# A change to a kernel

A Trainium2 kernel in raw Bass. Each change is traced through the code before it is run; then its result is given, and at the end why.

## The inputs

From the reference program:

~~~python
kernel_name = 'mk_adaln_ffn_d2_seqx_r4_9d0da3'
~~~

The reference program's inputs, by name, type and shape:

~~~text
x: float32 [64, 64, 1024]
cond_128: float32 [64, 128]
fside_S_0: float32 [64]
L0_cond_W0: float32 [128, 128]
L0_cond_b0: float32 [128]
L0_cond_W1: float32 [128, 128]
L0_cond_b1: float32 [128]
L0_cond_W2: float32 [128, 8]
L0_cond_b2: float32 [8]
L0_cond_weight: float32 [8, 64, 64, 1]
L0_cond_bias_k: float32 [8, 64]
L0_ffn_weight: float32 [1024, 1024]
L0_ffn_lora_A: float32 [8, 1024, 16]
L0_ffn_lora_B: float32 [8, 16, 1024]
L0_ffn_gw1: float32 [32, 1024]
L0_ffn_gb1: float32 [32]
L0_ffn_ln_gamma: float32 [32]
L0_ffn_ln_beta: float32 [32]
L0_ffn_gw2: float32 [8, 32]
L0_ffn_gb2: float32 [8]
L1_cond_weight: float32 [64, 16, 9]
L1_cond_c_weight: float32 [64, 128]
L1_ffn_W: float32 [1024, 1024]
L1_ffn_b: float32 [1024]
L1_ffn_Wq: float32 [256, 1024]
L1_ffn_Wk: float32 [256, 1024]
L1_ffn_A: float32 [8, 16, 1024]
L1_ffn_Bm: float32 [8, 1024, 16]
~~~

## The kernel

This version passes the check below. Parts that the changes do not touch are left out, as marked.

~~~python
from contextlib import ExitStack
import numpy as np
import concourse.bass as bass
from concourse import mybir
P = 128
B, C, D = 64, 64, 1024
J = D // P
TILES = B * C // P
E, R = 8, 16
ER = E * R
HG = 32
GRP, GC = 4, 16
TAPS, PAD = 9, 4
KATT, HID, EMB = 8, 128, 128
CAPACITY = int(3.0 * B * C / E)
ALPHA0 = 1.0 / R
LN_EPS = 1e-05
DK = 32
SCALE1 = float(1.0 / np.sqrt(DK))
OUT0 = HG + ER + D
BANK0 = 396
QK = E * DK
BANKS1 = [(0, 320), (320, 640), (640, 1152), (1152, 1664)]
OUT1 = 1664
ROW = ER + D
TMP0, Y0 = HG, HG + ER
END = HG + ROW
AHEAD, XB = 3, 4
SPLIT = BANK0 - HG
COLS0 = [BANK0, BANK0, OUT0 - 2 * BANK0]
S = J
W = P + 1
WS = 3 * P // 2
BG = 2 * GRP
ALU = mybir.AluOpType
ACT = mybir.ActivationFunctionType
# ... lines 37 to 39 left out
X = mybir.AxisListType.X
def program(nc, a, out):
    with ExitStack() as ctx:
        def sb(name, shape, dt=F32):
            return ctx.enter_context(nc.sbuf_tensor(name, shape, dt))
        def psum(name, shape):
            return ctx.enter_context(nc.psum_tensor(name, shape, F32))
        def sem(name):
            return ctx.enter_context(nc.semaphore(name))
        def pair(name):
            return [sem(f"{name}0"), sem(f"{name}1")]
        spill = nc.dram_tensor("spill", (B * C, ROW), F32, kind="Internal").ap()
        cond_rows = nc.dram_tensor("cond_rows", (B, C), F32, kind="Internal").ap()
        x1_round = nc.dram_tensor("x1_round", (2, 2, P, D // 2), F32, kind="Internal").ap()
        def f32(ap):
            return ap.bitcast(F32)
        def positions(u, h):
            return x1_round[u, h].rearrange("(b c) (s i) -> (c s) b i", c=GC, i=P)
        weights = sb("weights", [P, J * OUT1 * 2], F32R)
        w0 = weights[:, 0:3 * J * 2 * BANK0].rearrange("p (k j s n) -> p k j s n", k=3, j=J, s=2)
        w1 = weights[:, :].rearrange("p (j s n) -> p j s n", j=J, s=2)
        lhs_h = sb("lhs_h", [P, 2, J, P], F32R)
        lhs_l = sb("lhs_l", [P, 2, J, P], F32R)
# ... lines 63 to 72 left out
        xo = sb("xo", [P, 2, D])
# ... lines 74 to 81 left out
        lb0_h, lb0_l, lb1_h, lb1_l = (lora_b[:, k * D:(k + 1) * D] for k in range(4))
# ... lines 83 to 125 left out
        hw_h, hw_l = hw_hl[:, 0:P], hw_hl[:, P:2 * P]
# ... lines 127 to 130 left out
        def set_halves(part_of, h, w):
            n = part_of * 6 + h * 3 + w
            return [sets[n][:, 0:P], sets[n][:, P:2 * P]] if n < len(sets) else last_set
# ... lines 134 to 141 left out
        def by_batch(t):
            return isinstance(t, int) and t < 2
        def run_of(t, part_of, b, g):
            g0, flat = [r for r in runs01[t][part_of, b] if r[0] <= g][-1]
            return flat[:, (g - g0) * WS:(g - g0 + 1) * WS]
        def stationary(t, part_of, h, g, w):
            if by_batch(t):
                return run_of(t, part_of, h, g)[:, 64 * w:64 * w + P]
            return set_halves(part_of, h, w)[g]
        def z_blocks(w):
            return z[:, :, :].rearrange("p (b g) w -> p b g w", b=2)[:, :, :, w:w + P - 1:2]
        def tokens_of(t, tokens, h):
            if by_batch(t):
                return tokens[:, :, 64 * h:64 * h + 64]
            return tokens[:, :, :].rearrange("p j (b t) -> p j b t", b=2)[:, :, :, 32 * h:32 * h + 32]
        ps = psum("ps", [P, 8, 512])
        BY0, BM0, BC = (4, 5, 7), (1, 2, 3), (0, 6)
        BM_END = (4, 6)
        BP0, BP1, BQ = (0, 1), (2, 3), (4, 5, 6, 7)
# ... lines 161 to 167 left out
        CPACK = 754
# ... lines 169 to 189 left out
        def banks(name):
            return [sem(f"{name}_{k}") for k in range(3)]
# ... lines 192 to 195 left out
        counted, counts_pe = sem("counted"), sem("counts_pe")
        passed_dve, passed_sp, passed_pool = sem("passed_dve"), sem("passed_sp"), sem("passed_pool")
        passed_act = sem("passed_act")
        tables = sem("tables")
        link_s = sem("dve_link")
        row_in, tmp_in = pair("row_in"), sem("tmp_in")
        gexp, tmpw_ready = sem("gexp"), sem("tmpw_ready")
        tw_t, tw_hi, tw_lo = sem("tw_t"), sem("tw_hi"), sem("tw_lo")
        lora0, x1_ready, xb_ready = sem("lora0"), sem("x1_ready"), sem("xb_ready")
        x1_out, z_in = pair("x1_out"), sem("z_in")
        blank = sem("blank")
        z_hi, z_lo = sem("z_hi"), sem("z_lo")
        conv_done, conv_part, conv_read = sem("conv_done"), sem("conv_part"), sem("conv_read")
        cv_hi, cv_lo = sem("cv_hi"), sem("cv_lo")
        q_done, q_copied, k_done, hw_ready = sem("q_done"), sem("q_copied"), sem("k_done"), sem("hw_ready")
        sm_max, sm_exp = sem("sm_max"), sem("sm_exp")
        hw_t, hw_hi, hw_lo = sem("hw_t"), sem("hw_hi"), sem("hw_lo")
        y_done, y_read, stored = sem("y_done"), sem("y_read"), pair("stored")
        last_stored = pair("last_stored")
        def half_x(t, h):
            return xo[:, t, 512 * h:512 * h + 512].rearrange("p (j t) -> p j t", j=4)
        def later(t, n):
            return not isinstance(t, int) or t >= n
        def tiles(eng, body, head=2, tail=2):
            for t in range(head):
                body(t, t % 2, t // 2)
            with eng.Fori(head // 2, (TILES - tail) // 2) as it:
                for u in range(2):
                    body(it * 2 + u, u, it)
            for t in range(TILES - tail, TILES):
                body(t, t % 2, t // 2)
        def periods(eng, body):
            for t in range(8):
                body(t, t % XB, t // 2)
            with eng.Fori(2, 6) as it:
                for b in range(XB):
                    body(it * XB + b, b, it * 2 + b // 2)
            for t in range(24, TILES - AHEAD):
                body(t, t % XB, t // 2)
        def item(t, k):
            return (k - 1) * AHEAD + t - (TILES - AHEAD)
        def is_end(t, k):
            return isinstance(t, int) and t >= TILES - AHEAD and k > 0
        CATCH_UP = 24
        def routed(t):
            return t + 2 if isinstance(t, int) and t > CATCH_UP else t + 1
        def y_slot(t, k):
            if isinstance(t, int) and k == 0 and t in (1, 2):
                return t
            return (1, 2)[item(t, k) % 2] if is_end(t, k) else k
        def slot_before(t, k):
            if isinstance(t, int) and t < 3 and k == 0:
                return None
            if at(t, 0):
                return 0, k
            if is_end(t, k):
                i = item(t, k)
                return (i + 1, TILES - AHEAD - 1) if i < 2 else (1 + (i - 2) // AHEAD, TILES - AHEAD + (i - 2) % AHEAD)
            return k, t - 1
        def mix_bank(t, k):
            return BM_END[item(t, k) % 2] if is_end(t, k) else BM0[k]
        def row_part(t, u, k):
            lo, hi = BANK0 * k, min(BANK0 * k + BANK0, OUT0)
            return row_last[:, lo - BANK0:hi - BANK0] if at(t, TILES - 1) and k > 0 else row[:, u, lo:hi]
        def tw_bank(t):
            if isinstance(t, int) and t < 2:
                return BP1[t]
            return BQ[2] if at(t, 2) else BQ[1]
        def x1_row(t, u):
            return y01[t] if isinstance(t, int) and t < 2 else row[:, u, Y0:END]
        def at(t, n):
            return isinstance(t, int) and t == n
        def before_end(t, n):
            return not isinstance(t, int) or t + n < TILES
# ... lines 270 to 277 left out
        NCH = len(chunks)
# ... lines 279 to 282 left out
        THIRD = N1 + 1
# ... lines 284 to 286 left out
        before = [{8: [0, 1, 2, 3], 9: [4, 5, 6, 7], 11: [8], N0: [9, 11], N0 + 1: [11]}.get(n) or
                  [m for m in range(n) if where[m] == where[n]][-1:] for n in range(NCH)]
        aside = {4: N_LB0, 5: N_CONV, 6: N_LB1, 7: N1}
        def low_of(n):
            mine = [len(parts_of(m)) for m in range(n + 1) if (m in by_pool) == (n in by_pool)]
            return (stage_lo_pool if n in by_pool else stage_lo), sum(mine)
        def highs(n):
            return sum(len(parts_of(m)) for m in range(n + 1))
        def parts_of(n):
            src, hi, lo = chunks[n]
            if n != THIRD:
                return [(src, staged(n), hi, lo)]
            ends = [0, D, D + C * KATT, OUT1]
            free = [xo[:, 0, :], consts[:, 0:C * KATT], attc[:, :, :].rearrange("p t k -> p (t k)")]
            return [(src[:, a0:a1], to[:, 0:a1 - a0], hi[:, a0:a1], lo[:, a0:a1])
                    for a0, a1, to in zip(ends, ends[1:], free)]
        def staged(n):
            shape = chunks[n][1].shape[1:]
            size = int(np.prod(shape))
            flat = buffers[where[n]][:, 0:size]
            if len(shape) == 1:
                return flat
            return flat.rearrange("p (k n) -> p k n", k=shape[0]) if len(shape) == 2 else \
                flat.rearrange("p (m g n) -> p m g n", m=shape[0], g=shape[1])
        block = ctx.enter_context(nc.Block())
        @block.sync
        def _(sp):
            def chunk(n):
                for m in before[n]:
                    sp.wait_ge(*low_of(m))
                for src, to, _, _ in parts_of(n):
                    sp.dma_start(to, src).then_inc(stage_in[where[n]], 16)
            def load_xt(t, u):
                sp.dma_start(xo[:, u, :], a["xt"][bass.ts(t, P), :]).then_inc(xt_in[u], 16)
            def load_xr0(t, u):
                sp.dma_start(row[:, u, 0:BANK0], a["xr"][bass.ts(t, P), 0:BANK0]).then_inc(xr0_in[u], 16)
            def load_xr12(t, u):
                dst = row_last[:, :] if at(t, TILES - 1) else row[:, u, BANK0:OUT0]
                landed = last_in if at(t, TILES - 1) else xr12_in[u]
                sp.dma_start(dst, a["xr"][bass.ts(t, P), BANK0:OUT0]).then_inc(landed, 16)
            def spill0(t, u):
                sp.dma_start(spill[bass.ts(t, P), 0:SPLIT], row[:, u, HG:BANK0]).then_inc(spilled0[u], 16)
            def spill12(t, u):
                src = row_last[:, :] if at(t, TILES - 1) else row[:, u, BANK0:OUT0]
                sp.dma_start(spill[bass.ts(t, P), SPLIT:ROW], src).then_inc(spilled12[u], 16)
            def load_bias(t, u):
                src = cond_rows.rearrange("b o -> (b o)")[bass.ts(t, P)]
                sp.dma_start(bias_in[:, u, :], src.unsqueeze(0).to_broadcast([P, P])).then_inc(bias_ld[u], 16)
            sp.dma_start(xo[:, 0, 0:512], a["xt"][0:P, 0:512]).then_inc(first_in, 16)
            for n in range(4):
                chunk(n)
            sp.dma_start(xo[:, 0, 512:D], a["xt"][0:P, 512:D]).then_inc(xt_in[0], 16)
            for n in range(4, 8):
                chunk(n)
            sp.dma_start(cbuf[:, 0:CPACK], a["cpack"]).then_inc(cond_in, 16)
            sp.dma_start(xo[:, 1, 0:512], a["xt"][P:2 * P, 0:512]).then_inc(second_in, 16)
            sp.dma_start(xo[:, 1, 512:D], a["xt"][P:2 * P, 512:D]).then_inc(xt_in[1], 16)
            sp.wait_ge(x_lo, 1)
            load_xt(2, 0)
# ... lines 346 to 371 left out
            def counts(*values):
                return [v if isinstance(v, int) else sp.snap(v) for v in values]
            def x1_store(t, u):
                ready = counts(t * 2 + 1, t * 2 + 2)
                src = x1_row(t, u)
                if later(t, 2):
                    loaded_before, = counts(t * 32 - 32)
                    sp.wait_ge(z_in, loaded_before)
                    sp.sem_inc(passed_sp, 1)
                for h in range(2):
                    sp.wait_ge(x1_ready, ready[h])
                    q = slice(512 * h, 512 * h + 512)
                    sp.dma_start(x1_round[u, h], src[:, q]).then_inc(x1_out[h], 16)
            def z_load(t, u):
                out_done, split_before = counts(t * 16 + 16, t * 24)
                if at(t, 0):
                    sp.wait_ge(blank, 1)
                if later(t, 1):
                    sp.wait_ge(z_hi, split_before)
                    sp.wait_ge(z_lo, split_before)
                    sp.sem_inc(passed_sp, 1)
                for h in range(2):
                    sp.wait_ge(x1_out[h], out_done)
                    sp.sem_inc(passed_sp, 1)
                    w = 1 - h
                    sp.dma_start(z[64 * h:64 * h + 64, :, w:w + P], positions(u, h)).then_inc(z_in, 16)
# ... lines 398 to 423 left out
            def load_row(t, u):
                sp.dma_start(row[:, u, HG:END], spill[bass.ts(t, P), :]).then_inc(row_in[u], 16)
            periods(sp, phase_a)
            first_end = TILES - AHEAD
# ... lines 428 to 465 left out
            def next_row(t, u):
                added, left = counts(t * 2 - 2, t * 16 - 16)
                sp.wait_ge(xb_ready, added)
                for h in range(2):
                    sp.wait_ge(x1_out[h], left)
                    sp.sem_inc(passed_sp, 1)
                load_row(t, u)
            def next_bias(t, u):
                read_before, = counts(t * 8 - 8)
                sp.wait_ge(conv_read, read_before)
                sp.sem_inc(passed_sp, 1)
                load_bias(t, u)
            def phase_b(t, u, it):
                if before_end(t, 2):
                    next_bias(t + 2, u)
                    x1_store(t + 2, u)
                if before_end(t, 3):
                    next_row(t + 3, 1 - u)
                if before_end(t, 2):
                    z_load(t + 2, u)
                if at(t, TILES - 1):
                    for h in range(2):
                        sp.wait_ge(y_read, t * 2 + h + 1)
                        q = slice(512 * h, 512 * h + 512)
                        sp.dma_start(out[bass.ts(t, P), q], xo[:, u, q]).then_inc(last_stored[h], 16)
                    return
                twice, = counts(t * 2 + 2)
                sp.wait_ge(y_read, twice)
                sp.sem_inc(passed_sp, 1)
                sp.dma_start(out[bass.ts(t, P), :], xo[:, u, :]).then_inc(stored[u], 16)
            tiles(sp, phase_b, tail=4)
            for u in range(2):
                sp.wait_ge(stored[u], (TILES // 2 - u) * 16)
                sp.wait_ge(last_stored[u], 16)
        @block.gpsimd
        def _(pool):
            pool.memset(f32(ones[:, :]), 1.0).then_inc(zeroed, 1)
            pool.memset(eps[:, :], LN_EPS).then_inc(zeroed, 1)
            pool.memset(f32(mix_hl[:, :, :, :]), 0.0).then_inc(zeroed, 1)
            pool.memset(count[:, :], 0.0).then_inc(zeroed, 1)
            def mix_product(t):
                if later(t, 1):
                    pool.wait_ge(mix_ready, t * 2)
                    pool.sem_inc(passed_pool, 1)
                coef = attc[:, bass.ds(t, 1), :].to_broadcast([P, C, KATT])
                pool.tensor_tensor(mixw[:, :, :], attw[:, :, :], coef, ALU.mult).then_inc(mix_terms, 1)
            def row_init0(t, u, it):
                pool.wait_ge(biased0, t + 1)
                pool.wait_ge(xr0_in[u], it * 16 + 16)
                dst = row[:, u, 0:BANK0]
                pool.tensor_tensor(dst, dst, biased[:, 0:BANK0], ALU.add).then_inc(row_ready0, 1)
            def row_init12(t, u, it):
                pool.wait_ge(biased12, t + 1)
                if at(t, TILES - 1):
                    pool.wait_ge(last_in, 16)
                else:
                    pool.wait_ge(xr12_in[u], it * 16 + 16)
                dst = row_last[:, :] if at(t, TILES - 1) else row[:, u, BANK0:OUT0]
                pool.tensor_tensor(dst, dst, biased[:, BANK0:OUT0], ALU.add).then_inc(row_ready12, 1)
            def split_lo(n):
                pool.wait_ge(stage_hi, highs(n))
                _, hi, lo = chunks[n]
                pool.tensor_tensor(lo, staged(n), f32(hi), ALU.subtract).then_inc(stage_lo_pool, 1)
            pool.wait_ge(consts_in, 16)
            pool.wait_ge(attc_ready, 1)
# ... lines 531 to 534 left out
            def phase_a(t, b, it):
                u = b % 2
                if before_end(t, 4):
                    mix_product(t + 4)
                row_init12(t + 1, 1 - u, it + u)
                if before_end(t, 3):
                    row_init0(t + 3, 1 - u, it + 1 + u)
                if isinstance(t, int) and t in aside:
                    split_lo(aside[t])
                if at(t, 2):
                    pool.memset(z[:, :, :], 0.0).then_inc(blank, 1)
# ... lines 546 to 551 left out
            def phase_b(t, u, it):
                if at(t, 0):
                    pool.wait_ge(*low_of(THIRD))
                if at(t, 1):
                    split_lo(N1 + 4)
                    pool.wait_ge(z_lo, 48)
                    pool.wait_ge(spilled12[1], TILES // 2 * 16)
                pool.wait_ge(x1_ready, t * 2 + 2)
                if later(t, 2):
                    pool.wait_ge(stored[u], it * 16)
                src = x1_row(t, u)
                natural = xo[:, u, :].rearrange("p (i j) -> p j i", j=J)
                for h in range(2):
                    q = slice(512 * h, 512 * h + 512)
                    pool.tensor_tensor(natural[:, PAD * (1 - h):PAD * (1 - h) + J // 2, :],
                                       src[:, q].rearrange("p (s i) -> p s i", i=P),
                                       b1bc[:, q].rearrange("p (s i) -> p s i", i=P), ALU.add).then_inc(xb_ready, 1)
            tiles(pool, phase_b, tail=4)
        @block.scalar
        def _(act):
            def split_hi(n):
# ... lines 573 to 583 left out
                for _, whole_part, hi, _ in parts_of(n):
                    act.activation(hi, whole_part, ACT.Copy).then_inc(stage_hi, 1)
            def x_high(t, b, it):
                act.wait_ge(xt_in[b % 2], it * 16 + 16)
                if later(t, XB):
                    act.wait_ge(main_done[2], t - AHEAD)
                act.activation(x_hl[b][0], xo[:, b % 2, :].rearrange("p (j t) -> p j t", j=J),
                               ACT.Copy).then_inc(x_hi, 1)
            def y_high(t, k):
                act.wait_ge(main_done[k], t + 1)
                previous = slot_before(t, k)
                if previous is not None:
                    act.wait_ge(mix_done[previous[0]], previous[1] + 1)
                slot = y_slot(t, k)
                act.activation(yh[:, slot, 0:COLS0[k]], ps[:, BY0[slot], 0:COLS0[k]], ACT.Copy).then_inc(y_hi[k], 1)
            def bias0_of(t):
                if later(t, 1):
                    act.wait_ge(row_ready0, t)
                    act.sem_inc(passed_act, 1)
                act.activation(biased[:, 0:BANK0], wsum[:, 0:BANK0], ACT.Copy,
                               scale=aggc[:, bass.ds(t, 1)]).then_inc(biased0, 1)
            def bias12_of(t):
                if later(t, 1):
                    act.wait_ge(row_ready12, t)
                    act.sem_inc(passed_act, 1)
                act.activation(biased[:, BANK0:OUT0], wsum[:, BANK0:OUT0], ACT.Copy,
                               scale=aggc[:, bass.ds(t, 1)]).then_inc(biased12, 1)
            def column_sums(k):
                act.wait_ge(wsum_done, k + 1)
                act.activation(wsum[:, BANK0 * k:BANK0 * k + COLS0[k]], ps[:, BM0[k], 0:COLS0[k]],
                               ACT.Copy).then_inc(wsum_ready, 1)
            def root(t):
                act.wait_ge(var_ready, t + 1)
                act.activation(sc[:, 0:1], mv[:, 1:2], ACT.Sqrt, bias=eps[:, 0:1]).then_inc(std_ready, 1)
# ... lines 618 to 646 left out
            for h in range(2):
                q = slice(64 * h, 64 * h + 64)
                pick = ps[q, BC[1], 192:192 + B].rearrange("p (t two) -> p two t", two=2)[:, h, :]
                act.activation(aggc[q, :], pick, ACT.Copy).then_inc(aggc_ready, 1)
            act.wait_ge(wsum_ready, 1)
            act.wait_ge(aggc_ready, 2)
# ... lines 653 to 685 left out
            def tw_high(t):
                act.wait_ge(tw_t, t + 1)
                if later(t, 1):
                    act.wait_ge(lora0, t * 2)
                act.activation(tw_h, ps[:, tw_bank(t), 0:P], ACT.Copy).then_inc(tw_hi, 1)
            def z_high(t):
                if at(t, 0):
                    act.wait_ge(main_done[1], TILES)
                if at(t, 1):
                    act.wait_ge(mix_done[2], TILES)
                act.wait_ge(z_in, t * 32 + 32)
                if later(t, 2):
                    act.wait_ge(conv_done, t * 2)
                for h in range(2):
                    if by_batch(t):
                        for g, flat in runs01[t][0, h]:
                            run = flat.rearrange("p (g w i) -> p w g i", w=3, i=64)
                            n = run.shape[2]
                            for w in range(3):
                                act.activation(run[:, w], z_blocks(w)[:, h, g:g + n], ACT.Copy).then_inc(z_hi, n)
                        continue
                    for w in range(3):
                        act.activation(sets[h * 3 + w].rearrange("p (g b i) -> p b g i", g=2, b=2),
                                       z_blocks(w)[:, :, 2 * h:2 * h + 2], ACT.Copy).then_inc(z_hi, 4)
            def conv_high(t, u):
                for h in range(2):
                    act.wait_ge(conv_read, t * 8 + h * 4 + 4)
                    if h == 0 and later(t, 2):
                        act.wait_ge(y_done, t * 2 - 2)
                    act.activation(tokens_of(t, lhs_h[:, u], h), tokens_of(t, whole, h), ACT.Copy).then_inc(cv_hi, 1)
            def q_copy(t):
                act.wait_ge(q_done, t + 1)
                if later(t, 1):
                    act.wait_ge(hw_ready, t * 2)
                act.activation(qs, ps[:, BQ[0], 0:320], ACT.Copy).then_inc(q_copied, 1)
            def soft_exp(t):
                act.wait_ge(sm_max, t + 1)
                act.activation(e8[:, :], s8[:, :], ACT.Exp, bias=sc[:, 5:6], scale=SCALE1).then_inc(sm_exp, 1)
            def hw_high(t):
                act.wait_ge(hw_t, t + 1)
                if later(t, 1):
                    act.wait_ge(y_done, t * 2)
                act.activation(hw_h, ps[:, BQ[0], 384:512], ACT.Copy).then_inc(hw_hi, 1)
            y_high(TILES - 1, 0)
            bias12_of(TILES - 2)
# ... lines 731 to 747 left out
            conv_high(0, 0)
            y_high(TILES - 1, 2)
            split_hi(N1 + 5)
            z_high(1)
            def phase_b(t, u, it):
                if at(t, 0):
                    split_hi(N1 + 6)
                if before_end(t, 2):
                    tw_high(t + 2)
                if at(t, 0):
                    split_hi(N1 + 7)
                q_copy(t)
                soft_exp(t)
                if before_end(t, 1):
                    conv_high(t + 1, 1 - u)
                hw_high(t)
                if before_end(t, 2):
                    z_high(t + 2)
            tiles(act, phase_b, tail=4)
        @block.vector
        def _(dve):
            links = {"base": 0, "n": 0}
            def restart(base):
                links["base"], links["n"] = base, 0
            def link(ins, alone=False):
                links["n"] += 1
                ins.then_inc(link_s, 1)
                dve.wait_ge(link_s, links["base"] + links["n"])
                if alone:
                    dve.sem_inc(passed_dve, 1)
            def split_lo(n, first=0, count=3):
                dve.wait_ge(stage_hi, highs(n))
                for _, whole_part, hi, lo in parts_of(n)[first:first + count]:
                    dve.tensor_tensor(lo, whole_part, f32(hi), ALU.subtract).then_inc(stage_lo, 1)
            def mix_matrix(t, b):
                if later(t, XB):
                    dve.wait_ge(mix_terms, t - AHEAD)
# ... lines 785 to 796 left out
            def x_low(t, b):
                dve.wait_ge(x_hi, t + 1)
                hi, lo = x_hl[b]
                dve.tensor_tensor(lo, xo[:, b % 2, :].rearrange("p (j t) -> p j t", j=J), f32(hi),
                                  ALU.subtract).then_inc(x_lo, 1)
            def y_low(t, k):
                dve.wait_ge(y_hi[k], t + 1)
                slot, n = y_slot(t, k), COLS0[k]
                dve.tensor_tensor(yl[:, slot, 0:n], ps[:, BY0[slot], 0:n], f32(yh[:, slot, 0:n]),
                                  ALU.subtract).then_inc(y_lo[k], 1)
            def evict(t, u, k):
                dve.wait_ge(mix_done[k], t + 1)
                dve.wait_ge(row_ready0 if k == 0 else row_ready12, t + 1)
                dst = row_part(t, u, k)
                dve.tensor_tensor(dst, ps[:, mix_bank(t, k), 0:dst.shape[1]], dst, ALU.add).then_inc(mix_read[k], 1)
            def route(t, u):
                hg = row[:, u, 0:HG]
# ... lines 814 to 830 left out
                link(dve.tensor_tensor(dv, top[:, 1:2], top[:, 0:1], ALU.subtract))
                dve.tensor_tensor(count[:, :], count[:, :], oh, ALU.add).then_inc(counted, 1)
                dve.wait_ge(counted, t + 1)
            MIX_LINKS, ROUTE_LINKS = 3, 11
            A_LINKS = MIX_LINKS + ROUTE_LINKS
# ... lines 836 to 854 left out
            dve.wait_ge(cond_pe, 3)
            dve.tensor_tensor(lg, ps[0:B, BC[0], 64:64 + KATT], cb2, ALU.add).then_inc(cond_dve, 1)
            dve.wait_ge(cond_dve, 1)
            dve.tensor_reduce(am[:, 0:1], lg, X, ALU.max, negate=True).then_inc(cond_dve, 1)
# ... lines 859 to 867 left out
            dve.tensor_copy(attT, ps[0:KATT, BC[1], 64:64 + B]).then_inc(cond_dve, 1)
            dve.tensor_tensor(ctxo, ps[0:B, BC[1], 128:128 + C], fs_bc, ALU.add).then_inc(cond_dve, 1)
            dve.wait_ge(cond_pe, 6)
            dve.tensor_copy(attc[:, :, :].rearrange("p t k -> p (t k)"),
# ... lines 872 to 892 left out
            A_BASE = 2 + AHEAD * (MIX_LINKS + 1) + 1 + ROUTE_LINKS
            assert links["n"] == A_BASE - 2, links["n"]
            def links_before(t):
                caught_up = isinstance(t, int) and t > CATCH_UP
                return A_BASE + t * A_LINKS + (1 if later(t, 1) else 0) + (ROUTE_LINKS if caught_up else 0)
# ... lines 898 to 941 left out
            def x1_add(t, u):
                base = x1_row(t, u)
                if isinstance(t, int) and t < 2:
                    dve.wait_ge(row_in[t], 16)
                for h in range(2):
                    dve.wait_ge(lora0, t * 2 + h + 1)
                    q = slice(512 * h, 512 * h + 512)
                    dve.tensor_tensor(base[:, q], ps[:, BP0[h], :], base[:, q], ALU.add).then_inc(x1_ready, 1)
            def gates(t, u, it):
                first = isinstance(t, int) and t < 2
                src = tmp01[:, t, :] if first else row[:, u, TMP0:TMP0 + ER]
                wexp = oh_all[:, bass.ds(t, 1), 0:E].rearrange("p a e -> p (a e)")
                if first:
                    dve.wait_ge(tmp_in, 32)
                else:
                    dve.wait_ge(row_in[u], it * 16 + 16)
                if later(t, 1):
                    dve.wait_ge(tw_t, t)
                dve.tensor_tensor(tmpw[:, :, :], src.rearrange("p (e r) -> p e r", e=E),
                                  wexp[:, :, None].to_broadcast([P, E, R]), ALU.mult).then_inc(tmpw_ready, 1)
            def tw_low(t):
                dve.wait_ge(tw_hi, t + 1)
                dve.tensor_tensor(tw_l, ps[:, tw_bank(t), 0:P], f32(tw_h), ALU.subtract).then_inc(tw_lo, 1)
            def z_low(t):
                for h in range(2):
                    if by_batch(t):
                        dve.wait_ge(z_hi, t * 24 + h * 12 + 12)
                        for g, flat in runs01[t][1, h]:
                            if at(t, 0) and g == 3:
                                dve.wait_ge(lora0, 4)
                            run = flat.rearrange("p (g w i) -> p w g i", w=3, i=64)
                            n = run.shape[2]
                            high = [f for g0, f in runs01[t][0, h] if g0 <= g][-1]
                            skip = (g - max(g0 for g0, _ in runs01[t][0, h] if g0 <= g)) * WS
                            high = high[:, skip:skip + n * WS].rearrange("p (g w i) -> p w g i", w=3, i=64)
                            for w in range(3):
                                dve.tensor_tensor(run[:, w], z_blocks(w)[:, h, g:g + n], f32(high[:, w]),
                                                  ALU.subtract).then_inc(z_lo, n)
                        continue
                    for w in range(3):
                        dve.wait_ge(z_hi, t * 24 + h * 12 + w * 4 + 4)
                        n = 6 + h * 3 + w
                        high = sets[h * 3 + w].rearrange("p (g b i) -> p b g i", g=2, b=2)
                        if n < len(sets):
                            dve.tensor_tensor(sets[n].rearrange("p (g b i) -> p b g i", g=2, b=2),
                                              z_blocks(w)[:, :, 2 * h:2 * h + 2], f32(high),
                                              ALU.subtract).then_inc(z_lo, 4)
                            continue
                        for g in range(2):
                            dve.tensor_tensor(last_set[g].rearrange("p (b i) -> p b i", b=2),
                                              z_blocks(w)[:, :, 2 * h + g], f32(high[:, :, g]),
                                              ALU.subtract).then_inc(z_lo, 2)
            def conv_read_low(t, u, it):
                if at(t, 0):
                    for k in range(2):
                        dve.wait_ge(x1_out[k], 16)
                    dve.wait_ge(xb_ready, 2)
                for h in range(2):
                    dve.wait_ge(conv_done, t * 2 + h + 1)
# ... lines 1001 to 1006 left out
                    if by_batch(t):
# ... lines 1008 to 1011 left out
                        dve.tensor_tensor(dst, part0, add[:, :, None, :].to_broadcast([P, GRP, J, GC]),
                                          ALU.add).then_inc(conv_part, 4)
                        dve.wait_ge(conv_part, t * 8 + h * 4 + 4)
                        dve.tensor_tensor(dst, part1, dst, ALU.add).then_inc(conv_read, 4)
                        if at(t, 0) and h == 0:
                            evict(T2, 0, 2)
# ... lines 1018 to 1021 left out
                    for b in range(2):
                        for k in range(2):
                            q, to = slice(64 * b, 64 * b + 64), slice(64 * k, 64 * k + 64)
                            dve.tensor_tensor(where_to[to, b], parts[q, :, k, 0],
                                              add[to, b, :, None, :].to_broadcast([64, 2, J, GC]),
                                              ALU.add).then_inc(conv_part, 1)
                    dve.wait_ge(conv_part, t * 8 + h * 4 + 4)
                    for b in range(2):
                        for k in range(2):
                            q, to = slice(64 * b, 64 * b + 64), slice(64 * k, 64 * k + 64)
                            dve.tensor_tensor(where_to[to, b], parts[q, :, k, 1], where_to[to, b],
                                              ALU.add).then_inc(conv_read, 1)
                for h in range(2):
                    dve.wait_ge(cv_hi, t * 2 + h + 1)
                    dve.tensor_tensor(tokens_of(t, lhs_l[:, u], h), tokens_of(t, whole, h),
                                      f32(tokens_of(t, lhs_h[:, u], h)), ALU.subtract).then_inc(cv_lo, 1)
            y_low(T3, 0)
            evict(T1 - 1, 0, 2)
# ... lines 1040 to 1053 left out
            B_BASE = links_before(TILES - AHEAD) + links["n"]
# ... lines 1055 to 1078 left out
            S_LINKS = 6
# ... lines 1080 to 1086 left out
                link(dve.tensor_reduce(sc[:, 6:7], s8[:, :], X, ALU.max))
                dve.tensor_scalar(sc[:, 5:6], sc[:, 6:7], -SCALE1, None, ALU.mult).then_inc(sm_max, 1)
                dve.wait_ge(sm_exp, t + 1)
                link(dve.tensor_reduce(sc[:, 6:7], e8[:, :], X, ALU.add))
                link(dve.reciprocal(sc[:, 6:7], sc[:, 6:7]))
                link(dve.tensor_scalar(w8[:, :], e8[:, :], sc[:, 6:7], None, ALU.mult))
                if later(t, 1):
                    dve.wait_ge(hw_t, t)
                half = E // 2
                for h, src in ((0, qs[:, QK:QK + 64]), (1, ps[:, BQ[1], QK:QK + 64])):
                    ins = dve.tensor_tensor(hw[:, half * h:half * h + half, :],
                                            src.rearrange("p (e r) -> p e r", e=half),
                                            w8[:, half * h:half * h + half, None].to_broadcast([P, half, R]), ALU.mult)
                    ins.then_inc(hw_ready, 1)
            def hw_low(t):
                dve.wait_ge(hw_hi, t + 1)
                dve.tensor_tensor(hw_l, ps[:, BQ[0], 384:512], f32(hw_h), ALU.subtract).then_inc(hw_lo, 1)
            def y_out(t, u):
                for h in range(2):
                    dve.wait_ge(y_done, t * 2 + h + 1)
                    if h == 0:
                        dve.wait_ge(xb_ready, t * 2 + 2)
                    o = xo[:, u, 512 * h:512 * h + 512]
                    dve.tensor_tensor(o, ps[:, BQ[2 + h], :], o, ALU.add).then_inc(y_read, 1)
            def phase_b(t, u, it):
                if at(t, 0):
                    z_low(1)
                if at(t, 0):
                    split_lo(N1 + 6)
                if before_end(t, 2):
                    tw_low(t + 2)
                if at(t, 0):
                    split_lo(N1 + 7)
                if before_end(t, 2):
                    x1_add(t + 2, u)
                experts(t)
                if before_end(t, 1):
                    conv_read_low(t + 1, 1 - u, it + u)
                hw_low(t)
                if before_end(t, 3):
                    gates(t + 3, 1 - u, it + u + 1)
                if before_end(t, 2):
                    z_low(t + 2)
                y_out(t, u)
            tiles(dve, phase_b, tail=4)
        @block.tensor
        def _(pe):
            def split_product(out_ap, lhs, rhs, first=True, last=True):
                pe.matmul(out_ap, lhs[0], rhs[0], start=first, stop=False, skip_group_check=True)
                pe.matmul(out_ap, lhs[0], rhs[1], start=False, stop=False, skip_group_check=True)
                return pe.matmul(out_ap, lhs[1], rhs[0], start=False, stop=last, skip_group_check=True)
            def keep_warm(n):
                for _ in range(n):
                    pe.matmul(ps[:, BC[1], :], ones[:, :], wide, start=True, stop=True,
                              skip_group_check=True)
            def cond(step):
                if step == 0:
                    pe.wait_ge(cond_in, 16)
                    pe.matmul(ps[:, BC[0], 0:B], cw0, emb_t, start=True, stop=True).then_inc(cond_pe, 1)
                elif step == 1:
                    pe.wait_ge(cond_act, 1)
                    pe.matmul(ps[:, BC[1], 0:B], cw1, h1, start=True, stop=True).then_inc(cond_pe, 1)
                elif step == 2:
# ... lines 1150 to 1161 left out
            def column_sums(k):
                n = COLS0[k]
                for j in range(J):
                    if j % 4 == 0:
                        pe.wait_ge(*low_of(6 + k * 2 + j // 4))
                    for s in range(2):
                        mm = pe.matmul(ps[:, BM0[k], 0:n], ones[:, :], w0[:, k, j, s, 0:n],
                                       start=(j == 0 and s == 0), stop=(j == J - 1 and s == 1), skip_group_check=True)
                mm.then_inc(wsum_done, 1)
            def first_bank():
                (hi, lo), product, sums = x_hl[0], ps[:, BY0[0], 0:BANK0], ps[:, BM0[0], 0:BANK0]
                for j in range(J):
                    w_hi, w_lo, first, last = w0[:, 0, j, 0, :], w0[:, 0, j, 1, :], j == 0, j == J - 1
                    if j % 4 == 0:
                        pe.wait_ge(*((first_hi, 1) if first else (x_hi, 1)))
                    pe.wait_ge(stage_hi, j + 1)
                    pe.matmul(product, hi[:, j, :], w_hi, start=first, stop=False, skip_group_check=True)
                    pe.matmul(sums, ones[:, :], w_hi, start=first, stop=False, skip_group_check=True)
                    if j % 4 == 0:
                        pe.wait_ge(*((first_lo, 1) if first else (x_lo, 1)))
                    pe.matmul(product, lo[:, j, :], w_hi, start=False, stop=False, skip_group_check=True)
                    pe.wait_ge(*low_of(j))
# ... lines 1184 to 1239 left out
            def phase_a(t, b, it):
                main(t, b, 1)
                if at(t, 0):
                    mix(1, 1, 0)
                    column_sums(2)
                mix(t + 2, (b + 2) % XB, 0)
                main(t, b, 2)
                mix(t, b, 1)
                main(t + AHEAD, (b + AHEAD) % XB, 0)
                mix(t, b, 2)
            periods(pe, phase_a)
            def tw_turn(t):
                pe.wait_ge(tmpw_ready, t + 1)
                pe.transpose(ps[:, tw_bank(t), 0:P], tmpw[:, :, :].rearrange("p e r -> p (e r)"), eye[:, :]).then_inc(tw_t, 1)
            def lora_first(t):
                pe.wait_ge(tw_hi, t + 1)
                pe.wait_ge(tw_lo, t + 1)
                if later(t, 1):
                    if at(t, 1):
                        pe.wait_ge(x1_ready, 2)
                    else:
                        pe.wait_ge(conv_read, t * 8 - 8)
                for h in range(2):
                    q = slice(512 * h, 512 * h + 512)
                    split_product(ps[:, BP0[h], :], (tw_h, tw_l), (lb0_h[:, q], lb0_l[:, q])).then_inc(lora0, 1)
            def conv(t, h):
                pe.wait_ge(z_lo, t * 24 + h * 12 + 12)
# ... lines 1267 to 1278 left out
                    return
                for g in range(2):
                    dst = ps[:, (BP1, BP0)[h][g], :].rearrange("p (k s n) -> p k s n", k=2, s=2)
                    both = conv_hl[:, :, 2 * h + g, :, :]
                    for w, out_k, rows in ((1, slice(0, 2), slice(0, 2)), (0, slice(0, 1), slice(1, 2)),
                                           (2, slice(1, 2), slice(0, 1))):
                        pe.matmul(dst[:, out_k], stationary(t, 0, h, g, w), both[:, rows], start=(w == 1), stop=False,
                                  skip_group_check=True)
                        mm = pe.matmul(dst[:, out_k, 0, :], stationary(t, 1, h, g, w), both[:, rows, 0, :], start=False,
                                       stop=(w == 2), skip_group_check=True)
                mm.then_inc(conv_done, 1)
            def second(t, u, k, j0, j1, done=None):
                lo, hi = BANKS1[k]
                for n in range(j0, j1):
                    j = n
                    if at(t, 0):
                        j = order1[n]
                        pe.wait_ge(*low_of(N1 + n))
                    mm = split_product(ps[:, BQ[k], 0:hi - lo], (lhs_h[:, u, j, :], lhs_l[:, u, j, :]),
                                       (w1[:, j, 0, lo:hi], w1[:, j, 1, lo:hi]), n == 0, n == J - 1 and k < 2)
                if done is not None:
                    mm.then_inc(done, 1)
            T1, T2, T3 = TILES - 3, TILES - 2, TILES - 1
            B1, B2, B3 = T1 % XB, T2 % XB, T3 % XB
            main(T1, B1, 1, 0, 4)
            mix(T3, B3, 0)
            main(T1, B1, 1, 4, 8)
            main(T2, B2, 1, 0, 6)
            pe.wait_ge(counted, TILES)
            pe.matmul(ps[:, BC[0], 0:2 * E], f32(ones[:, :]), count[:, :], start=True, stop=True).then_inc(counts_pe, 1)
            main(T2, B2, 1, 6, 8)
            mix(T1, B1, 1)
            main(T3, B3, 1, 0, 4)
            tw_turn(0)
            mix(T2, B2, 1)
            main(T3, B3, 1, 4, 6)
            pe.wait_ge(*low_of(N_LB0))
            lora_first(0)
# ... lines 1317 to 1333 left out
            def phase_b(t, u, it):
                nxt = before_end(t, 1)
                pe.wait_ge(cv_hi, t * 2 + 2)
                pe.wait_ge(cv_lo, t * 2 + 2)
                if later(t, 1):
                    pe.wait_ge(hw_lo, t)
                    pe.wait_ge(hw_ready, t * 2)
                if at(t, 0):
                    pe.wait_ge(mix_read[2], TILES - 1)
                    for n in range(J):
                        if n == 6:
                            pe.wait_ge(tw_lo, 3)
                            second(0, 0, 2, 0, 4)
                        if n == 7:
                            lora_first(2)
                        second(0, 0, 0, n, n + 1, q_done if n == J - 1 else None)
                        second(0, 0, 1, n, n + 1, k_done if n == J - 1 else None)
                        if n == 1:
                            mix(T3, B3, 2)
                            second(0, 0, 3, 0, 1)
                        if 0 < n < 6:
                            second(0, 0, 3, n, n + 1)
                        if n == 4:
                            pe.wait_ge(mix_read[2], TILES)
                            tw_turn(2)
                else:
                    second(t, u, 0, 0, 4)
                    if before_end(t, 2):
                        tw_turn(t + 2)
                    second(t, u, 0, 4, 8, q_done)
                    if before_end(t, 2):
                        lora_first(t + 2)
                    second(t, u, 1, 0, 8, k_done)
                if nxt:
                    conv(t + 1, 0)
                if later(t, 1):
                    pe.wait_ge(y_read, t * 2)
                    second(t, u, 2, 0, 4)
                if nxt:
                    conv(t + 1, 1)
                late = 5 if at(t, TILES - 1) else 7
                second(t, u, 2, 4, late)
                pe.wait_ge(hw_ready, t * 2 + 2)
                pe.transpose(ps[:, BQ[0], 384:512], hw[:, :, :].rearrange("p e r -> p (e r)"),
                             eye[:, :]).then_inc(hw_t, 1)
                second(t, u, 2, late, 8)
                if not at(t, TILES - 1):
                    second(t, u, 3, 6 if at(t, 0) else 0, 8)
                pe.wait_ge(hw_hi, t + 1)
                pe.wait_ge(hw_lo, t + 1)
                for h in range(2):
                    if at(t, TILES - 1) and h == 1:
                        second(t, u, 3, 0, 8)
                    q = slice(512 * h, 512 * h + 512)
                    split_product(ps[:, BQ[2 + h], :], (hw_h, hw_l), (lb1_h[:, q], lb1_l[:, q]),
                                  first=False).then_inc(y_done, 1)
            tiles(pe, phase_b, tail=4)
def by_position(w):
    w = w.reshape(w.shape[:-1] + (P, J))
    w = np.concatenate([w[..., J - PAD:], w[..., :J - PAD]], axis=-1)
    return np.swapaxes(w, -1, -2).reshape(w.shape[:-2] + (D,))
def laid_out(v):
    f = {k: np.ascontiguousarray(np.asarray(w)) for k, w in v.items()}
    rows = f["x"].reshape(B * C, D)
    a = {"xt": rows.reshape(TILES, P, J, P).transpose(0, 3, 2, 1).reshape(TILES * P, D),
         "xr": np.concatenate([np.tile(f["L0_ffn_gb1"], (B * C, 1)), np.zeros((B * C, ER), rows.dtype),
                               by_position(rows)], axis=1)}
    bias_k = np.zeros((P, 2 * C), np.float32)
    bias_k[0:KATT] = np.tile(f["L0_cond_bias_k"], (1, 2))
    b = np.arange(B)[:, None]
    by_batch = np.zeros((P, KATT + C + P + TILES), np.float32)
# ... lines 1405 to 1412 left out
    a["consts"] = np.concatenate([np.concatenate([attw, attw]), np.eye(P, dtype=np.float32),
                                  np.tile(np.arange(E, dtype=np.float32), (P, 1))], axis=1)
# ... lines 1415 to 1435 left out
def kernel(**inputs):
    import concourse.bacc as bacc
    from concourse.bass_utils import run_bass_kernel_spmd
    arrays = laid_out(inputs)
    nc = bacc.Bacc("TRN2", target_bir_lowering=False, num_devices=1, dynamic_dma_scratch_size=4096)
    a = {n: nc.dram_tensor(f"in_{n}", w.shape, mybir.dt.from_np(w.dtype), kind="ExternalInput").ap()
         for n, w in arrays.items()}
    out = nc.dram_tensor("out_x", (B * C, D), F32, kind="ExternalOutput").ap()
    program(nc, a, out)
    r = run_bass_kernel_spmd(nc, [{f"in_{n}": w for n, w in arrays.items()}], core_ids=[0])
    return r.results[0]["out_x"].reshape(B, C, D)
~~~

## The check

Each version is built for the chip and then run in the instruction-level simulator with its race detector on. The run must end, and the outputs must be finite and agree with the reference within bounds. A version can fail by a data race, a semaphore race, a deadlock, NaN or inf, wrong values, a read of memory that it has not written, or a refusal by the build. The simulator fills memory that was never written with NaN and refuses most reads of bytes that still belong to an earlier tile.

## Change 1, to the kernel above

~~~diff
--- before.py
+++ after.py
@@ -232,6 +232,7 @@
                     body(it * XB + b, b, it * 2 + b // 2)
             for t in range(24, TILES - AHEAD):
                 body(t, t % XB, t // 2)
+        last_runs = [(BQ[2], slice(0, 512)), (BQ[3], slice(512, 768)), (BP1[0], slice(768, 1024))]
         def item(t, k):
             return (k - 1) * AHEAD + t - (TILES - AHEAD)
         def is_end(t, k):
@@ -484,10 +485,9 @@
                 if before_end(t, 2):
                     z_load(t + 2, u)
                 if at(t, TILES - 1):
-                    for h in range(2):
-                        sp.wait_ge(y_read, t * 2 + h + 1)
-                        q = slice(512 * h, 512 * h + 512)
-                        sp.dma_start(out[bass.ts(t, P), q], xo[:, u, q]).then_inc(last_stored[h], 16)
+                    for n, (_, q) in enumerate(last_runs):
+                        sp.wait_ge(y_read, t * 2 + n + 1)
+                        sp.dma_start(out[bass.ts(t, P), q], xo[:, u, q]).then_inc(last_stored[min(n, 1)], 16)
                     return
                 twice, = counts(t * 2 + 2)
                 sp.wait_ge(y_read, twice)
@@ -496,7 +496,7 @@
             tiles(sp, phase_b, tail=4)
             for u in range(2):
                 sp.wait_ge(stored[u], (TILES // 2 - u) * 16)
-                sp.wait_ge(last_stored[u], 16)
+                sp.wait_ge(last_stored[u], 16 + 16 * u)
         @block.gpsimd
         def _(pool):
             pool.memset(f32(ones[:, :]), 1.0).then_inc(zeroed, 1)
@@ -1102,6 +1102,13 @@
                 dve.wait_ge(hw_hi, t + 1)
                 dve.tensor_tensor(hw_l, ps[:, BQ[0], 384:512], f32(hw_h), ALU.subtract).then_inc(hw_lo, 1)
             def y_out(t, u):
+                if at(t, TILES - 1):
+                    dve.wait_ge(xb_ready, t * 2 + 2)
+                    for n, (bank, q) in enumerate(last_runs):
+                        dve.wait_ge(y_done, t * 2 + n + 1)
+                        o = xo[:, u, q]
+                        dve.tensor_tensor(o, ps[:, bank, 0:q.stop - q.start], o, ALU.add).then_inc(y_read, 1)
+                    return
                 for h in range(2):
                     dve.wait_ge(y_done, t * 2 + h + 1)
                     if h == 0:
@@ -1381,9 +1388,16 @@
                     second(t, u, 3, 6 if at(t, 0) else 0, 8)
                 pe.wait_ge(hw_hi, t + 1)
                 pe.wait_ge(hw_lo, t + 1)
+                if at(t, TILES - 1):
+                    for n, (bank, q) in enumerate(last_runs):
+                        dst = ps[:, bank, 0:q.stop - q.start]
+                        cols = slice(BANKS1[2][0] + q.start, BANKS1[2][0] + q.stop)
+                        for j in range(J if n else 0):
+                            split_product(dst, (lhs_h[:, u, j, :], lhs_l[:, u, j, :]),
+                                          (w1[:, j, 0, cols], w1[:, j, 1, cols]), j == 0, False)
+                        split_product(dst, (hw_h, hw_l), (lb1_h[:, q], lb1_l[:, q]), first=False).then_inc(y_done, 1)
+                    return
                 for h in range(2):
-                    if at(t, TILES - 1) and h == 1:
-                        second(t, u, 3, 0, 8)
                     q = slice(512 * h, 512 * h + 512)
                     split_product(ps[:, BQ[2 + h], :], (hw_h, hw_l), (lb1_h[:, q], lb1_l[:, q]),
                                   first=False).then_inc(y_done, 1)
~~~

### Trace

1. The hunks in order:
 - A new list `last_runs`: bank `BQ[2]` with columns 0..512, `BQ[3]` with 512..768, `BP1[0]` with 768..1024.
 - SP `phase_b`, last tile: three output DMAs from `xo[:, u, q]` in place of two. They wait on `y_read` and increment `last_stored[min(n, 1)]`.
 - SP tail: the wait on `last_stored[u]` becomes `16 + 16 * u`.
 - DVE `y_out`, last tile: three adds PSUM + `xo`, waiting on `xb_ready` and `y_done`, incrementing `y_read`.
 - PE `phase_b`, last tile: `second(t, u, 3, 0, 8)` goes. Inline products over `w1` columns and the lora product into three banks replace it, with three `y_done` increments and a `return`.

2. Names and numbers. TILES = 4096/128 = 32, so the last tile is t = 31, u = 1. `BP0, BP1, BQ = (0, 1), (2, 3), (4, 5, 6, 7)` stands above the new list in the same function, so the list is ((6, 0:512), (7, 512:768), (2, 768:1024)). The runs cover 0..1024 with no gap or overlap, and no run passes 512 fp32 of a bank. `tiles(..., tail=4)` gives t = 28..31 as Python ints, so `at(t, 31)` holds on SP, DVE and PE alike, outside the Fori.

3. Weight columns. `BANKS1[2][0]` is 640. Run 1 takes 1152:1408 and run 2 takes 1408:1664, which is the old bank-3 range (1152, 1664) cut in two, and 1664 = OUT1 is the end of `w1`. Run 0 runs `range(0)` inline products. Its base is built by `second(t, u, 2, 0, 4)`, `second(t, u, 2, 4, 5)` and `second(t, u, 2, 5, 8)`, so j = 0..7 each once. The lora operand `lb1_h[:, q]` uses the same q, of widths 512, 256 and 256, equal to the widths of `dst`.

4. Accumulation flags. For runs 1 and 2, j = 0 passes first=True, so its first matmul has `start=True`; j = 1..7 pass first=False, and last is False throughout. The lora product has `first=False` and default last=True. Does a start clear another open group? The Trainium skill's page on PSUM says a first matmul clears the written bits of the whole 2 KiB bank on its quadrants. Runs 1 and 2 sit in banks 7 and 2; bank 6 has its own group. By the time run 2 starts, no group that still needs accumulation lives in bank 2, if the conv output there is finished. Run 0 is issued with start=False onto bank 6, whose group was started at n = 0 in `second`. The numbers come out as the same sum.

5. Bank 2, the new PSUM use. The last previous writer is `conv(31, 0)`, issued by PE in phase t = 30, since h = 0 takes `(BP1, BP0)[0]`, banks 2 and 3. Its reader is DVE `conv_read_low(31)`, called in DVE phase 30. Is that read ordered before the PE start at t = 31? DVE ends each half with `.then_inc(conv_read, 1)` four times, after `dve.wait_ge(conv_part, t * 8 + h * 4 + 4)`, so the first adds are finished as well. ACT `conv_high(31)` waits `conv_read` at 31*8 + 4 = 252 and then 256 before its two `cv_hi` increments. PE opens phase 31 with `pe.wait_ge(cv_hi, t * 2 + 2)`, which is 64 = 32 tiles times 2 halves. 256 is the whole count of conv_read over 32 tiles, so every read of part0 and part1 has completed. The definitions of `parts` fall in left-out lines, but any PSUM reads there feed those same adds. The chain closes.

6. Other users of bank 2 at that time. `tw_bank` gives `BP1[t]` only for t < 2. `lora_first` writes BP0, and its last call is t = 31 in phase 29. `evict` uses `BM0` banks 1..3 for early items and `BM_END` (4, 6) for the late ones, all in the opening of phase b at the latest. `before_end(31, 1)` is false, so no conv follows. Bank 2 is free from the cv_hi wait onward.

7. Bank 7. Its last user is the add of t = 30, h = 1, whose `y_read` count reaches 62. PE in phase 31 runs `pe.wait_ge(y_read, t * 2)` = 62 before `second(t, u, 2, 0, 4)`, and that wait stays. PE then starts bank 7 after it. The removed `second(..., 3, ...)` carried no wait of its own for t = 31, so nothing leaves with it.

8. Concurrency of PE and DVE. After the first `y_done` increment DVE reads bank 6 while PE writes bank 7, then reads 7 while PE writes 2. These are different banks each time, and run n is read only after its own increment, attached to the last matmul. The skill's TensorE page states that MATMULs complete in program order, so the increment on the third lora matmul covers the earlier ones in that bank.

9. Counts of `y_done`. 31 tiles times 2 give 62 before t = 31. DVE waits 62 + n + 1 = 63, 64, 65, and PE adds three. Other waiters: `conv_high` waits at most 2*31 - 2 = 60, `hw_high` at t = 31 waits 62. No wait can be met early by the extra increment, as it is the 65th.

10. Counts of `y_read`. SP waits 63, 64, 65, DVE increments three times, and PE's highest wait is 62. SP for t = 30 waits 62. Each wait has one producer in one engine.

11. Bytes of `xo`. DVE now waits `xb_ready` at 64 once before all three adds. Pool's two interleaved additions write `natural`, spread over the whole row, and both are done at 64. The add is in place over q; the DMA of run n reads q after its `y_read`, while DVE writes a disjoint column range. No write into `xo` slot 1 follows.

12. Output semaphore. Run 0 adds 16 to `last_stored[0]`; runs 1 and 2 add 16 each to `last_stored[1]`. Can the shared semaphore pass early with two DMAs in flight? The skill's DMA page warns that a wait for one DMA's share can be filled by the other's engines. Here the only wait on it is 16 + 16 = 32, the full total of both, which no partial completion reaches. `last_stored[0]` is waited at 16. The rows `out[3968:4096, q]` written are disjoint by column.

13. Deadlock and tail. PE waits `hw_hi` and `hw_lo` at 32 before the block; DVE calls `hw_low(31)` before `y_out(31)`, and ACT `hw_high(31)` needs `hw_t`, given by the transpose ahead. DVE then needs only PE. The `return` on PE skips just the two-half loop, on DVE just the same in `y_out`, and on SP the ordinary store, as before.

14. Operands. Outputs are fp32 PSUM of 256 or 512 columns, stationary 128 columns, moving 256 columns of the same F32R tiles; the DVE add has one PSUM input and one SBUF input, both on 128 partitions. Nothing new in kind appears.

15. Weighing. No fault was found. The riskiest access is the start of the third run in bank 2, over conv output that DVE reads; `pe.wait_ge(cv_hi, t * 2 + 2)` through ACT's `conv_read` wait at 256 closes it. The forecast is a pass.

Verdict before the run: it passes the check (chance of passing: 93 in 100).

### Result

The version passed the check. It also gave the right result on a Trainium2 chip.

## Why change 1 passed

A near version failed with a data race:

~~~text
PsumBankConflict: PSUM bank conflict (core 0): Activation READ(ps) and the earlier DVE READ(ps) both use PSUM bank 7, partitions 0-31, and nothing orders them: the earlier instruction is DVE instruction #2140 and engine Activation is only synchronized with DVE instructions through #2138.
Prior Instruction I-4109 : DVE TensorCopy wait:S[y_done]>=64 out=[dt.float32@xo_set+1792:[[2048, 128], [1, 256]]] in=[dt.float32@ps_set+3840:[[4096, 128], [1, 256]]]  update:S[last_quarter1]++1
[cut]
~~~

From that version to this one (the hunks that bear on the fault; 4 others are left out):

~~~diff
--- before.py
+++ after.py
@@ -233,4 +233,5 @@
             for t in range(24, TILES - AHEAD):
                 body(t, t % XB, t // 2)
+        last_runs = [(BQ[2], slice(0, 512)), (BQ[3], slice(512, 768)), (BP1[0], slice(768, 1024))]
         def item(t, k):
             return (k - 1) * AHEAD + t - (TILES - AHEAD)
@@ -764,9 +764,4 @@
                 if before_end(t, 2):
                     z_high(t + 2)
-                if at(t, TILES - 1):
-                    act.wait_ge(y_done, t * 2 + 2)
-                    act.activation(xo[:, u, 512:768], ps[:, BQ[3], 0:256], ACT.Copy).then_inc(last_quarter[0], 1)
-                    act.wait_ge(last_quarter[0], 1)
-                    act.dma_start(out[bass.ts(t, P), 512:768], xo[:, u, 512:768]).then_inc(last_stored[1], 16)
             tiles(act, phase_b, tail=4)
         @block.vector
@@ -1108,5 +1103,12 @@
                 dve.tensor_tensor(hw_l, ps[:, BQ[0], 384:512], f32(hw_h), ALU.subtract).then_inc(hw_lo, 1)
             def y_out(t, u):
-                for h in range(1 if at(t, TILES - 1) else 2):
+                if at(t, TILES - 1):
+                    dve.wait_ge(xb_ready, t * 2 + 2)
+                    for n, (bank, q) in enumerate(last_runs):
+                        dve.wait_ge(y_done, t * 2 + n + 1)
+                        o = xo[:, u, q]
+                        dve.tensor_tensor(o, ps[:, bank, 0:q.stop - q.start], o, ALU.add).then_inc(y_read, 1)
+                    return
+                for h in range(2):
                     dve.wait_ge(y_done, t * 2 + h + 1)
                     if h == 0:
@@ -1138,7 +1136,4 @@
                     z_low(t + 2)
                 y_out(t, u)
-                if at(t, TILES - 1):
-                    dve.wait_ge(y_done, t * 2 + 2)
-                    dve.tensor_copy(xo[:, u, 768:D], ps[:, BQ[3], 256:512]).then_inc(last_quarter[1], 1)
             tiles(dve, phase_b, tail=4)
         @block.tensor
@@ -1398,7 +1389,14 @@
                 pe.wait_ge(hw_hi, t + 1)
                 pe.wait_ge(hw_lo, t + 1)
+                if at(t, TILES - 1):
+                    for n, (bank, q) in enumerate(last_runs):
+                        dst = ps[:, bank, 0:q.stop - q.start]
+                        cols = slice(BANKS1[2][0] + q.start, BANKS1[2][0] + q.stop)
+                        for j in range(J if n else 0):
+                            split_product(dst, (lhs_h[:, u, j, :], lhs_l[:, u, j, :]),
+                                          (w1[:, j, 0, cols], w1[:, j, 1, cols]), j == 0, False)
+                        split_product(dst, (hw_h, hw_l), (lb1_h[:, q], lb1_l[:, q]), first=False).then_inc(y_done, 1)
+                    return
                 for h in range(2):
-                    if at(t, TILES - 1) and h == 1:
-                        second(t, u, 3, 0, 8)
                     q = slice(512 * h, 512 * h + 512)
                     split_product(ps[:, BQ[2 + h], :], (hw_h, hw_l), (lb1_h[:, q], lb1_l[:, q]),
~~~

The likeliest place to break was bank 2, which the third run newly starts. Its previous content is the output of `conv(31, 0)`, read on DVE by the adds that increment `conv_part` and, after a wait on that, by those that increment `conv_read`. ACT's `conv_high` waits for `conv_read` at 252 and 256 before raising `cv_hi`, and PE opens the last phase with `pe.wait_ge(cv_hi, t * 2 + 2)`, 64. So the reads end before the start.

The other risk is two engines in one bank during read-out. In this version DVE alone reads each run, and each run has a bank of its own: 6, 7, 2. `dve.wait_ge(y_done, t * 2 + n + 1)` holds each read until PE has finished that bank, while PE moves to the next.

The near version put both quarters in bank 7. ACT read `ps[:, BQ[3], 0:256]` and DVE read `ps[:, BQ[3], 256:512]`, each after only `y_done` at 64, with no wait between them. The message names this pair: DVE input at `ps_set+3840`, which is 7 × 512 + 256, and an Activation read of bank 7. The skill's PSUM page states the rule: two engines on one bank and quadrant collide, reads against reads and disjoint columns included.

The trace in hindsight. The forecast was right. Step 5 decided the new bank, with step 8 for the read-out: the waits of 252, 256 and 64, the banks 6, 7 and 2, and the `y_done` waits of 63, 64 and 65 all recount. No step that carries the verdict is false. Two sentences are inexact: step 13's "DVE then needs only PE" passes over the `xb_ready` wait on Pool, which step 11 names and the old `y_out` also made, and step 14's moving width of 256 holds for runs 1 and 2, while the lora product of run 0 moves 512 columns. Step 5 leaned on left-out lines for what `parts` reads, and step 6 for the remaining `evict` calls; the pass settles both for the simulator, and the reported right result on the chip agrees. Step 12's shared semaphore is sound, because its only wait takes the full 32.

To carry over. When a last tile's read-out is split into smaller runs, check that no two engines read one PSUM bank unordered, even at disjoint columns. For a run moved to another bank, trace that bank's last reader to a wait on PE before the new start.
